# A change to a kernel

A Trainium2 kernel in Tile for eight cores. Each change is traced through the code before it is run; then its result is given, and at the end why.

## The inputs

From the reference program:

~~~python
kernel_name = 'mk_prb_d1_jaxref_r8_c0c512'
~~~

The reference program's inputs, by name, type and shape, before any split over the cores:

~~~text
L0_attn_hidden_states: bfloat16 [2, 512, 512]
L0_attn_qkv_w: bfloat16 [12288, 512]
L0_attn_out_w: bfloat16 [512, 4096]
L0_attn_gate_w: bfloat16 [4096, 512]
L0_attn_norm_w: bfloat16 [4096]
L0_ffn_W_base: bfloat16 [512, 512]
L0_ffn_b_base: bfloat16 [512]
L0_ffn_W_router: bfloat16 [8, 512]
L0_ffn_A: bfloat16 [8, 16, 512]
L0_ffn_B: bfloat16 [8, 512, 16]
~~~

## The kernel

This version passes the check below.

~~~python
import ml_dtypes
import numpy as np
from contextlib import ExitStack
import concourse.bass as bass
from concourse import mybir
F32 = mybir.dt.float32
BF16 = mybir.dt.bfloat16
AF = mybir.ActivationFunctionType
ALU = mybir.AluOpType
GROUPS = [list(range(8))]
ALL = ("core_a", "core_b", "hbm")
PIECES = [
    (0, (0, 1, 2, 3), 0, 512),
    (1, (0,), 0, 512),
    (1, (1,), 0, 512),
    (1, (2,), 0, 512),
    (1, (3,), 0, 256),
    (1, (3,), 256, 512),
]
ZP = [(0, (0, 1, 2, 3)), (1, (0, 1))]
def input_shard_spec():
    return {
        "L0_attn_qkv_w": (ALL, None),
        "L0_attn_gate_w": (ALL, None),
        "L0_attn_out_w": (None, ALL),
        "L0_attn_norm_w": (ALL,),
    }
def _slopes():
    h = np.arange(32, dtype=np.float64) + 1.0
    base = 1.0 / 2.0 ** (8.0 / 32)
    factor = 1.0 - 1 / (31 + 1e-05) + 1e-05
    return (base**h) * factor
def _tables():
    sl = _slopes().reshape(8, 1, 4, 1)
    t = np.arange(128)
    d = (t[None, :] - t[:, None])[None, :, None, :]
    dm = (np.exp(-sl * np.maximum(d, 0)) * (d >= 0)).reshape(8, 128, 512)
    qd = np.broadcast_to(np.exp(-sl * (t + 1.0)), (8, 128, 4, 128)).reshape(8, 128, 512)
    kd = np.exp(-sl[..., 0] * (127.0 - t)[None, :, None])
    kl = np.concatenate([kd, np.broadcast_to(np.exp(-sl[..., 0] * 128.0), (8, 128, 4))], axis=2)
    hi = kl.astype(ml_dtypes.bfloat16)
    lo = kl - hi.astype(np.float64)
    return np.concatenate([dm, qd, hi.astype(np.float64), lo], axis=2).astype(ml_dtypes.bfloat16)
def kernel(tc, ins, outs):
    nc = tc.nc
    x = ins["L0_attn_hidden_states"]
    qkv_w, gate_w = ins["L0_attn_qkv_w"], ins["L0_attn_gate_w"]
    out_w, norm_w = ins["L0_attn_out_w"], ins["L0_attn_norm_w"]
    W_base, b_base = ins["L0_ffn_W_base"], ins["L0_ffn_b_base"]
    W_router, A, B = ins["L0_ffn_W_router"], ins["L0_ffn_A"], ins["L0_ffn_B"]
    out = outs[0]
    table_dram = nc.inline_tensor(_tables(), name="table")
    rp = np.arange(128) % 16
    sel_np = np.zeros((128, 4, 128), ml_dtypes.bfloat16)
    for j in range(4):
        sel_np[np.arange(128), j, 64 + 16 * j + rp] = 1.0
    selx_np = np.zeros((128, 4, 128), ml_dtypes.bfloat16)
    for c in range(4):
        selx_np[np.arange(128), c, 16 * c + rp] = 1.0
        selx_np[np.arange(128), c, 64 + 16 * c + rp] = 1.0
    sel_np = np.concatenate([sel_np[:, 0:2], selx_np], axis=1)
    sel_dram = nc.inline_tensor(sel_np.reshape(128, 768), name="selmat")
    with ExitStack() as ctx:
        cst = ctx.enter_context(tc.tile_pool(name="cst", bufs=1))
        wk = ctx.enter_context(tc.tile_pool(name="wk", bufs=2))
        ps = ctx.enter_context(
            tc.tile_pool(name="ps", bufs=2, space=bass.MemoryType.PSUM)
        )
        ctx.enter_context(tc.manual_schedule())
        BUFS = {"proj": 3, "sc": 2, "at": 2, "misc": 1}
        def psum(shape, dt, tag, name):
            return ps.tile(shape, dt, name=name, tag=tag, bufs=BUFS[tag])
        xt = [cst.tile([128, 512], BF16, name=f"xt{i}") for i in range(4)]
        xt2 = [cst.tile([128, 2, 512], BF16, name=f"xu{i}") for i in range(2)]
        W = cst.tile([128, 4, 4, 384], BF16, name="W")
        gT = cst.tile([128, 4, 512], BF16, name="gT")
        owT = cst.tile([128, 4, 512], BF16, name="owT")
        wbT = cst.tile([128, 4, 512], BF16, name="wbT")
        AT = cst.tile([128, 4, 144], BF16, name="AT")
        TQ = cst.tile([128, 1040], BF16, name="TQ")
        kl = cst.tile([128, 8], F32, name="kl")
        nc.sync.dma_start(out=xt[0][:], in_=x[0, 0:128, :])
        tiny = cst.tile([128, 1], F32, name="tiny")
        warm = cst.tile([128, 512], BF16, name="warm")
        nc.vector.memset(tiny[:], 0.0)
        nc.vector.memset(warm[:], 1.0)
        for j in range(1, 4):
            nc.scalar.dma_start(out=xt[j][:], in_=x[0, 128 * j : 128 * j + 128, :])
        nc.scalar.activation(tiny[:], tiny[:], AF.Silu)
        pid = nc.sync.partition_id()
        for h in range(4):
            nc.sync.dma_start_transpose(W[:, :, h], qkv_w[384 * h : 384 * h + 384, :])
        xo = cst.tile([128, 512], BF16, name="xo")
        sel = cst.tile([128, 6, 128], BF16, name="sel")
        nw = cst.tile([128, 4], BF16, name="nw")
        bb = cst.tile([128, 512], BF16, name="bb")
        wr = cst.tile([16, 512], BF16, name="wr")
        bn = cst.tile([128, 4, 8, 16], BF16, name="bn")
        BT = cst.tile([128, 4, 128], BF16, name="BT")
        def own_loads():
            for b in range(2):
                nc.sync.dma_start(
                    out=xo[64 * b : 64 * b + 64, :],
                    in_=x[b].rearrange("(j s p) c -> s j p c", j=4, s=8)[
                        bass.ds(pid, 1)
                    ].rearrange("s j p c -> (s j) p c"),
                )
        def mid_loads():
            for i in range(2):
                nc.sync.dma_start(
                    out=xt2[i][:],
                    in_=x[1, 256 * i : 256 * i + 256, :].rearrange("(t p) c -> p t c", p=128),
                )
            nc.sync.dma_start(
                out=TQ[:], in_=table_dram[bass.ds(pid, 1)].rearrange("o p c -> (o p) c")
            )
            own_loads()
            with nc.allow_non_contiguous_dma(reason="small"):
                nc.sync.dma_start(out=nw[:], in_=norm_w[:].rearrange("(h p) -> p h", p=128))
            nc.sync.dma_start_transpose(gT[:], gate_w[:, :])
            nc.sync.dma_start_transpose(owT[:], out_w[:, :])
        def bn_loads():
            with nc.allow_non_contiguous_dma(reason="small"):
                for ob in range(4):
                    nc.gpsimd.dma_start(
                        out=bn[:, ob],
                        in_=B[:, 128 * ob : 128 * ob + 128, :].rearrange("e p r -> p e r"),
                    )
        def late_loads():
            nc.gpsimd.memset(wr[:], 0.0)
            nc.gpsimd.dma_start(out=wr[0:8, :], in_=W_router[:, :])
            nc.sync.dma_start(
                out=sel[:], in_=sel_dram[:, :].rearrange("p (a m) -> p a m", a=6)
            )
            with nc.allow_non_contiguous_dma(reason="small"):
                nc.sync.dma_start(
                    out=bb[:],
                    in_=b_base[:].rearrange("(o c) -> o c", o=1).broadcast_to([128, 512]),
                )
            nc.sync.dma_start_transpose(AT[:, :, 0:128], A[:, :, :].rearrange("e r d -> (e r) d"))
            nc.sync.dma_start_transpose(AT[:, :, 128:144], wr[:])
            nc.sync.dma_start_transpose(wbT[:], W_base[:, :])
            nc.sync.dma_start_transpose(BT[:], bn[:].rearrange("p o e r -> p (o e r)"))
        ident = cst.tile([128, 128], BF16, name="ident")
        nc.gpsimd.affine_select(
            out=ident[:], in_=warm[:, 0:128], pattern=[[-1, 128]],
            compare_op=ALU.is_equal, fill=0.0, base=0, channel_multiplier=1,
        )
        mhalf = cst.tile([128, 1], F32, name="mhalf")
        nc.vector.memset(mhalf[:], -0.5)
        pwm = psum([128, 512], F32, "misc", "pwarm")
        NW = 8
        for i in range(NW):
            nc.tensor.matmul(
                pwm[:], warm[:, 0:128], warm[:], start=(i == 0), stop=(i == NW - 1)
            )
        xnT = [cst.tile([128, 4, 512], BF16, name=f"xnT{b}") for b in range(2)]
        xoT = cst.tile([128, 4, 128], BF16, name="xoT")
        def ln_stats(t):
            st = wk.tile([128, 6], F32, name="st", bufs=9)
            mv = wk.tile([128, 2], F32, name="mv", bufs=9)
            nc.vector.bn_stats(st[:], t)
            nc.vector.bn_aggr(mv[:], st[:])
            return mv
        def ln_rstd(mv):
            rs = wk.tile([128, 1], F32, name="rs", bufs=9)
            ve = wk.tile([128, 1], F32, name="ve", bufs=9)
            nc.vector.tensor_scalar(ve[:], mv[:, 1:2], 1e-5, None, op0=ALU.add)
            nc.gpsimd.tensor_tensor(rs[:], ve[:], mhalf[:], op=ALU.pow)
            return mv, rs
        def ln_norm(t, mr):
            mv, rs = mr
            xn = wk.tile([128, 512], BF16, name="xn", bufs=9)
            nc.vector.tensor_scalar(
                xn[:], t, mv[:, 0:1], rs[:], op0=ALU.subtract, op1=ALU.mult
            )
            return xn
        def transp(xn, t):
            for a in range(2):
                pt = psum([128, 2, 128], BF16, "sc", "pt")
                for k in range(2):
                    c = 128 * (2 * a + k)
                    nc.tensor.transpose(pt[:, k], xn[:, c : c + 128], ident[:])
                nc.scalar.copy(xnT[0][:, 2 * a : 2 * a + 2, t : t + 128], pt[:])
        q, v, s_ = {}, {}, {}
        tg = [cst.tile([128, 4, 512], F32, name=f"tg{b}") for b in range(2)]
        def proj_T(b, lhs, dest, func, scale):
            p = psum([128, 512], F32, "proj", "pp")
            for k in range(4):
                nc.tensor.matmul(
                    p[:], lhs(k), xnT[b][:, k], start=(k == 0), stop=(k == 3)
                )
            nc.scalar.activation(dest, p[:], func, scale=scale)
        def proj_v(b, j):
            p = psum([128, 4, 128], F32, "proj", "pv")
            for k in range(4):
                nc.tensor.matmul(
                    p[:], xnT[b][:, k, 128 * j : 128 * j + 128],
                    W[:, k, :, 256:384],
                    start=(k == 0), stop=(k == 3),
                )
            r = cst.tile([128, 4, 128], BF16, name=f"v{b}{j}")
            nc.scalar.activation(r[:], p[:], AF.Silu)
            v[b, j] = r
        KT = {
            (b, i): cst.tile([128, 4, 2, 128], BF16, name=f"K{b}{i}")
            for b in range(2) for i in range(2)
        }
        def kk(b, h, t):
            return KT[b, h // 2][:, t, h % 2]
        def silu_qk(b, h, o, p):
            if o == 0:
                q[b, h] = cst.tile([128, 512], BF16, name=f"q{b}{h}")
                nc.scalar.activation(q[b, h][:], p[:], AF.Silu)
            else:
                nc.scalar.activation(
                    KT[b, h // 2][:, :, h % 2], p[:].rearrange("p (a c) -> p a c", a=4), AF.Silu
                )
        def half_mm(p, h, o, t, w):
            for k in range(4):
                nc.tensor.matmul(
                    p, W[:, k, h, o : o + 128], xnT[0][:, k, t : t + w],
                    start=(k == 0), stop=(k == 3),
                )
        def half_out(p, h, o, c):
            if o == 0:
                if c == 0:
                    q[0, h] = cst.tile([128, 512], BF16, name=f"q0{h}")
                nc.scalar.activation(q[0, h][:, 256 * c : 256 * c + 256], p[:], AF.Silu)
            else:
                nc.scalar.activation(
                    KT[0, h // 2][:, 2 * c : 2 * c + 2, h % 2],
                    p[:].rearrange("p (a c) -> p a c", a=2), AF.Silu,
                )
        def proj_half(h, o, c):
            p = psum([128, 256], F32, "proj", "ph")
            half_mm(p[:], h, o, 256 * c, 256)
            half_out(p, h, o, c)
        def v_head(p, j, h):
            for k in range(4):
                nc.tensor.matmul(
                    p[:, h], xnT[0][:, k, 128 * j : 128 * j + 128], W[:, k, h, 256:384],
                    start=(k == 0), stop=(k == 3),
                )
        def proj_qk(b, h, o):
            p = psum([128, 512], F32, "proj", "pp")
            for k in range(4):
                nc.tensor.matmul(
                    p[:], W[:, k, h, o : o + 128], xnT[b][:, k], start=(k == 0), stop=(k == 3)
                )
            silu_qk(b, h, o, p)
        def proj_q(b, h):
            proj_qk(b, h, 0)
            q_dec(b, h)
        def proj_k(b, h):
            proj_qk(b, h, 128)
        def proj_g(b, h):
            proj_T(
                b, lambda k: gT[:, k, 128 * h : 128 * h + 128], tg[b][:, h], AF.Tanh, 0.5
            )
        def score(b, h):
            p = psum([128, 4, 128], F32, "sc", "psc")
            for t in range(4):
                nc.tensor.matmul(
                    p[:, t], kk(b, h, t), q[b, h][:, 128 * t : 128 * t + 128],
                    start=True, stop=True,
                )
            s = wk.tile([128, 4, 128], BF16, name="s", bufs=8)
            nc.vector.tensor_tensor(
                s[:], p[:],
                TQ[:, 128 * h : 128 * h + 128]
                .rearrange("p (o c) -> p o c", o=1)
                .broadcast_to([128, 4, 128]),
                op=ALU.mult,
            )
            s_[b, h] = s
        kt, vd, qd, KV = {}, {}, {}, {}
        def k_tok(b, i):
            kt[b, i] = cst.tile([128, 6, 128], BF16, name=f"kt{b}{i}")
            nc.sync.dma_start_transpose(
                kt[b, i][:], KT[b, i][:, 0:3].rearrange("p t h c -> p (t h c)")
            )
        def q_dec(b, h):
            qd[b, h] = cst.tile([128, 3, 128], BF16, name=f"qd{b}{h}")
            nc.gpsimd.tensor_tensor(
                qd[b, h][:],
                q[b, h][:, 128:512].rearrange("p (t c) -> p t c", t=3),
                TQ[:, 512 + 128 * h : 640 + 128 * h]
                .rearrange("p (o c) -> p o c", o=1)
                .broadcast_to([128, 3, 128]),
                op=ALU.mult,
            )
        def v_dec(b, j, eng="dve"):
            vd[b, j] = cst.tile([128, 4, 128], BF16, name=f"vd{b}{j}")
            if eng == "pool":
                nc.gpsimd.tensor_tensor(
                    vd[b, j][:], v[b, j][:],
                    kl[:, 0:4].rearrange("p (h o) -> p h o", o=1).broadcast_to([128, 4, 128]),
                    op=ALU.mult,
                )
                return
            for h in range(4):
                nc.vector.tensor_scalar(
                    vd[b, j][:, h], v[b, j][:, h], kl[:, h : h + 1], None, op0=ALU.mult
                )
        def state(b, j):
            p = psum([128, 4, 128], F32, "proj", "pkv")
            for h in range(4):
                nc.tensor.matmul(
                    p[:, h], kt[b, h // 2][:, 2 * j + h % 2], vd[b, j][:, h],
                    start=True, stop=True,
                )
            KV[b, j] = cst.tile([128, 4, 128], BF16, name=f"KV{b}{j}")
            if j == 0:
                nc.scalar.copy(KV[b, j][:], p[:])
                return
            for h in range(4):
                nc.vector.scalar_tensor_tensor(
                    KV[b, j][:, h], KV[b, j - 1][:, h], kl[:, 4 + h : 5 + h], p[:, h],
                    op0=ALU.mult, op1=ALU.add,
                )
        y, sq, pa_ = {}, {}, {}
        def av(b, i, tag="at", hs=(0, 1, 2, 3)):
            n = len(hs)
            pa = psum([128, n, 128], F32, tag, "pa")
            for h in hs:
                ops = [(v[b, i][:, h], s_[b, h][:, i])]
                if i:
                    ops.append((KV[b, i - 1][:, h], qd[b, h][:, i - 1]))
                for m, (lt, rh) in enumerate(ops):
                    nc.tensor.matmul(
                        pa[:, h - hs[0]], lt, rh, start=(m == 0), stop=(m == len(ops) - 1)
                    )
            if hs[0] == 0:
                y[b, i] = wk.tile([128, 4, 128], BF16, name="y", bufs=4)
                sq[b, i] = wk.tile([128, 4, 128], BF16, name="sq", bufs=4)
            hr = slice(hs[0], hs[0] + n)
            nc.vector.scalar_tensor_tensor(
                y[b, i][:, hr], tg[b][:, hr, 128 * i : 128 * i + 128], 1.0, pa[:],
                op0=ALU.add, op1=ALU.mult,
            )
            pa_[b, i, hs[0]] = pa, hr
        pq_ = {}
        def square(b, i, h0=0):
            pa, hr = pa_[b, i, h0]
            nc.scalar.activation(sq[b, i][:, hr], pa[:], AF.Square)
        sa = {}
        def sumh(b, i):
            hf = wk.tile([128, 2, 128], BF16, name="hf", bufs=4)
            nc.vector.tensor_tensor(hf[:], sq[b, i][:, 0:2], sq[b, i][:, 2:4], op=ALU.add)
            sa[b, i] = hf
        def ssq(b, i):
            if i == 0:
                pq_[b] = psum([128, 4], F32, "misc", "pq")
            src = sa.get((b, i))
            n = 4 if src is None else 2
            if src is None:
                src = sq[b, i]
            for h in range(n):
                nc.tensor.matmul(
                    pq_[b][:, i : i + 1], src[:, h], warm[:, 0:1],
                    start=(h == 0), stop=(h == n - 1),
                )
        ow2 = cst.tile([128, 4, 512], BF16, name="ow2")
        nwf = cst.tile([128, 4], F32, name="nwf")
        def prep_ow():
            nc.vector.tensor_scalar(nwf[:], nw[:], 32.0, None, op0=ALU.mult)
            for h in range(4):
                nc.vector.tensor_scalar(
                    ow2[:, h], owT[:, h], nwf[:, h : h + 1], None, op0=ALU.mult
                )
        NE = range(len(PIECES))
        SH = [[128, len(js), hi - lo] for _, js, lo, hi in PIECES]
        po = [cst.tile(SH[e], BF16, name=f"po{e}") for e in NE]
        rc = [cst.tile(SH[e], BF16, name=f"rc{e}") if e else None for e in NE]
        rd = cst.tile([64, 512], BF16, name="rd")
        ev = [cst.tile(SH[e], BF16, name=f"ev{e}") for e in NE]
        zs = [cst.tile([128, len(js)], F32, name=f"zs{z}") for z, (_, js) in enumerate(ZP)]
        zrows = [slice(64 * b + 16 * js[0], 64 * b + 16 * js[-1] + 16) for b, js in ZP]
        zrt = [cst.tile([128, 8], F32, name=f"zr{z}") for z in range(len(ZP))]
        zr = [zrt[z][zrows[z], :] for z in range(len(ZP))]
        def outproj(b, j, c0=0, c1=512, tag="proj", eng="act"):
            for e, (pb, js, lo, hi) in enumerate(PIECES):
                if pb == b and j in js and lo <= c0 and c1 <= hi:
                    break
            p = psum([128, c1 - c0], F32, tag, "po")
            for h in range(4):
                nc.tensor.matmul(
                    p[:], y[b, j][:, h], ow2[:, h, c0:c1], start=(h == 0), stop=(h == 3)
                )
            dst = po[e][:, js.index(j), c0 - lo : c1 - lo]
            if eng == "act":
                nc.scalar.copy(dst, p[:])
            else:
                nc.vector.tensor_copy(dst, p[:])
        base = cst.tile([128, 512], F32, name="base")
        F = {}
        def ffn_b():
            ph = psum([128, 136], F32, "proj", "phl")
            for k in range(4):
                nc.tensor.matmul(ph[:], xoT[:, k], AT[:, k, 0:136], start=(k == 0), stop=(k == 3))
            lg = wk.tile([128, 8], F32, name="lg")
            hh = wk.tile([128, 128], F32, name="hh")
            nc.vector.tensor_copy(lg[:], ph[:, 128:136])
            nc.vector.tensor_copy(hh[:], ph[:, 0:128])
            mx = wk.tile([128, 8], F32, name="mx")
            ix = wk.tile([128, 8], mybir.dt.uint32, name="ix")
            nc.vector.max(out=mx[:], in_=lg[:])
            nc.vector.max_index(out=ix[:], in_max=mx[:], in_values=lg[:])
            ixf = wk.tile([128, 2], F32, name="ixf")
            nc.vector.tensor_copy(ixf[:], ix[:, 0:2])
            df = wk.tile([128, 1], F32, name="df")
            nc.vector.tensor_tensor(df[:], mx[:, 0:1], mx[:, 1:2], op=ALU.subtract)
            th = wk.tile([128, 1], F32, name="th")
            nc.scalar.activation(th[:], df[:], AF.Tanh, scale=0.5)
            io8 = wk.tile([128, 8], F32, name="io8")
            nc.gpsimd.iota(
                io8[:], pattern=[[1, 8]], base=0, channel_multiplier=0,
                allow_small_or_imprecise_dtypes=True,
            )
            xb = wk.tile([128, 512], F32, name="xb")
            nc.gpsimd.tensor_tensor(xb[:], xo[:], bb[:], op=ALU.add)
            F.update(th=th, io8=io8, xb=xb, hh=hh, ixf=ixf)
        def ffn_c():
            w12 = wk.tile([128, 2], F32, name="w12")
            nc.vector.tensor_scalar(w12[:, 0:1], F["th"][:], 1.0, None, op0=ALU.add)
            nc.vector.tensor_scalar(
                w12[:, 1:2], F["th"][:], -1.0, 1.0, op0=ALU.mult, op1=ALU.add
            )
            cb = wk.tile([128, 2, 8], F32, name="cb")
            for i in range(2):
                nc.vector.tensor_scalar(
                    cb[:, i], F["io8"][:], F["ixf"][:, i : i + 1], w12[:, i : i + 1],
                    op0=ALU.is_equal, op1=ALU.mult,
                )
            cmb = wk.tile([128, 8], F32, name="cmb")
            nc.vector.tensor_tensor(cmb[:], cb[:, 0], cb[:, 1], op=ALU.add)
            hw = wk.tile([128, 8, 16], BF16, name="hw")
            nc.vector.tensor_tensor(
                hw[:], F["hh"][:].rearrange("p (e r) -> p e r", e=8),
                cmb[:].rearrange("p (e o) -> p e o", o=1).broadcast_to([128, 8, 16]),
                op=ALU.mult,
            )
            F["hw"] = hw
        def ffn_d():
            pw = psum([128, 128], BF16, "proj", "pw")
            nc.tensor.transpose(pw[:], F["hw"][:].rearrange("p e r -> p (e r)"), ident[:])
            hwT = wk.tile([128, 128], BF16, name="hwT")
            nc.vector.tensor_copy(hwT[:], pw[:])
            pf = psum([128, 512], F32, "proj", "pf")
            for k in range(4):
                nc.tensor.matmul(pf[:], xoT[:, k], wbT[:, k], start=(k == 0), stop=False)
            nc.tensor.matmul(pf[:], hwT[:], BT[:].rearrange("p o c -> p (o c)"), start=False, stop=True)
            nc.vector.tensor_tensor(base[:], pf[:], F["xb"][:], op=ALU.add)
        rr = [cst.tile([128, 1], F32, name=f"rr{b}") for b in range(2)]
        def z_send(z):
            b, js = ZP[z]
            nc.vector.tensor_scalar(
                zs[z][:], pq_[b][:, js[0] : js[-1] + 1], 4096 * 1e-5 / 8, None, op0=ALU.add
            )
            s = SEMS.pop(0)
            inc = cc.remote_dma_broadcast_einops(
                zr[z], zs[z][:], remote_sem=s,
                rearrange="R (S p) j -> S (j p) R", sizes={"p": 16},
            )
            cc.wait_inc(s, inc, acquire=[zr[z]])
        def z_finish(z):
            b, js = ZP[z]
            o = zrows[z]
            ms = wk.tile([128, 1], F32, name="ms")
            nc.vector.tensor_reduce(
                ms[o, :], zr[z], axis=mybir.AxisListType.X, op=ALU.add
            )
            nc.gpsimd.tensor_tensor(rr[b][o, :], ms[o, :], mhalf[o, :], op=ALU.pow)
        zx = cst.tile([128, 2, 4], F32, name="zx")
        zxr = cst.tile([128, 8], F32, name="zxr")
        rrx = cst.tile([128, 1], F32, name="rrx")
        XR = {3: slice(0, 64), 4: slice(64, 128), 5: slice(64, 128)}
        bxt = [cst.tile([128, n, 128 // n], F32, name=f"bx{n}") for n in (1, 2)]
        bx = {3: bxt[0][:, 0], 4: bxt[1][:, 0], 5: bxt[1][:, 1]}
        rx = {
            e: cst.tile([128, (PIECES[e][3] - PIECES[e][2]) // 4], BF16, name=f"rx{e}")
            for e in (3, 4, 5)
        }
        def base_x(n):
            o = 64 * (n - 1)
            r = 96 + 16 * (n - 1)
            for c in range(4):
                nc.sync.dma_start(
                    out=bxt[n - 1][o + 16 * c : o + 16 * c + 16],
                    in_=base[r : r + 16, :].rearrange("p (n c f) -> p n c f", n=n, c=4)[:, :, c],
                )
        def zx_send():
            nc.vector.tensor_scalar(
                zx[:],
                pq_[1][:, 2:4].rearrange("p (j o) -> p j o", o=1).broadcast_to([128, 2, 4]),
                4096 * 1e-5 / 8, None, op0=ALU.add,
            )
            s = SEMS.pop(0)
            inc = cc.remote_dma_broadcast_einops(
                zxr[:], zx[:].rearrange("p j c -> p (j c)"), remote_sem=s,
                rearrange="R (S p) j -> S (j p) R", sizes={"p": 16},
            )
            cc.wait_inc(s, inc, acquire=[zxr[:]])
        def zx_finish():
            ms = wk.tile([128, 1], F32, name="msx")
            nc.vector.tensor_reduce(ms[:], zxr[:], axis=mybir.AxisListType.X, op=ALU.add)
            nc.gpsimd.tensor_tensor(rrx[:], ms[:], mhalf[:], op=ALU.pow)
        def reduce_x(e, tag):
            b, js, c0, c1 = PIECES[e]
            w = (c1 - c0) // 4
            pr = psum([128, w], F32, tag, "prx")
            for c in range(4):
                nc.tensor.matmul(
                    pr[:], sel[:, 2 + c], rc[e][:, 0, w * c : w * c + w],
                    start=(c == 0), stop=(c == 3),
                )
            o = XR[e]
            nc.vector.scalar_tensor_tensor(
                rx[e][o, :], pr[o, :], rrx[o, :], bx[e][o], op0=ALU.mult, op1=ALU.add
            )
        def gather_x(e, eng):
            s = SEMS.pop(0)
            dst = ev[e][:, 0].rearrange("p (c f) -> p c f", c=4)
            inc = cc.remote_dma_broadcast_einops(
                dst, rx[e][XR[e], :], remote_sem=s,
                repeat="R (c p) f -> S (R p) c f", sizes={"p": 16},
            )
            cc.wait_inc(s, inc, acquire=[dst])
            store(e, eng)
        def a2a(e):
            s = SEMS.pop(0)
            inc = cc.remote_dma_broadcast_einops(
                rc[e][:], po[e][:], remote_sem=s,
                rearrange="R (S p) j c -> S (R p) j c", sizes={"p": 16},
            )
            cc.wait_inc(s, inc, acquire=[rc[e][:]])
        res = [cst.tile([128, SH[e][2]], BF16, name=f"res{e}") for e in NE]
        def reduce(e, tag="sc"):
            b, js, c0, c1 = PIECES[e]
            pr = psum([128, c1 - c0], F32, tag, "pr")
            nc.tensor.matmul(pr[:], sel[:, js[0]], rc[e][:, 0], start=True, stop=True)
            lo = 64 * b + 32 * (js[0] // 2)
            o = slice(lo, lo + 32)
            nc.vector.scalar_tensor_tensor(
                res[e][o, :], pr[o, :], rr[b][o, 0:1], base[o, c0:c1],
                op0=ALU.mult, op1=ALU.add,
            )
        def scatter0():
            s = SEMS.pop(0)
            inc = cc.remote_dma_broadcast_einops(
                rd[:], po[0][:], remote_sem=s, op=ALU.add,
                reduce="R (S p) j c -> S (j p) c", sizes={"p": 16},
            )
            cc.wait_inc(s, inc, acquire=[rd[:]], acquire_for_writing=[po[0][:]])
        def reduce0():
            nc.vector.scalar_tensor_tensor(
                res[0][0:64, :], rd[:], rr[0][0:64, 0:1], base[0:64, :],
                op0=ALU.mult, op1=ALU.add,
            )
        def gather(e, eng=None):
            b, js, c0, c1 = PIECES[e]
            r0 = 64 * b + 16 * js[0]
            s = SEMS.pop(0)
            inc = cc.remote_dma_broadcast_einops(
                ev[e][:], res[e][r0 : r0 + 16 * len(js), :], remote_sem=s,
                repeat="R (j p) c -> S (R p) j c", sizes={"p": 16},
            )
            cc.wait_inc(s, inc, acquire=[ev[e][:]])
            if eng is not False:
                store(e, eng)
        def store(e, eng=None):
            b, js, c0, c1 = PIECES[e]
            (eng or nc.sync).dma_start(
                out=out[b, 128 * js[0] : 128 * js[-1] + 128, c0:c1].rearrange(
                    "(j q) c -> q j c", q=128
                ),
                in_=ev[e][:],
            )
        mv = [ln_stats(xt[0][:])]
        rs0 = ln_rstd(mv[0])
        mv.append(ln_stats(xt[1][:]))
        transp(ln_norm(xt[0][:], rs0), 0)
        rs1 = ln_rstd(mv[1])
        pv = [psum([128, 4, 128], F32, "at", "pv") for _ in range(2)]
        p0 = [psum([128, 256], F32, "proj", "ph") for _ in range(2)]
        def first(j, ks):
            t = slice(128 * j, 128 * j + 128)
            for k in ks:
                for o in (0, 128):
                    nc.tensor.matmul(
                        p0[o // 128][:, t], W[:, k, 0, o : o + 128], xnT[0][:, k, t],
                        start=(k == 0), stop=(k == 3),
                    )
                nc.tensor.matmul(
                    pv[j][:, 0], xnT[0][:, k, t], W[:, k, 0, 256:384],
                    start=(k == 0), stop=(k == 3),
                )
        first(0, (0, 1))
        transp(ln_norm(xt[1][:], rs1), 128)
        first(0, (2, 3))
        rs23 = []
        for j in (2, 3):
            mv.append(ln_stats(xt[j][:]))
            rs23.append(ln_rstd(mv[j]))
        for j in (2, 3):
            nc.sync.dma_start_transpose(
                xnT[0][:, :, 128 * j : 128 * j + 128], ln_norm(xt[j][:], rs23[j - 2])[:]
            )
        mid_loads()
        first(1, range(4))
        for o in (0, 128):
            half_out(p0[o // 128], 0, o, 0)
        for h in range(1, 4):
            proj_half(h, 0, 0)
            proj_half(h, 128, 0)
            for j in range(2):
                v_head(pv[j], j, h)
        for j in range(2):
            v[0, j] = cst.tile([128, 4, 128], BF16, name=f"v0{j}")
            nc.scalar.activation(v[0, j][:], pv[j][:], AF.Silu)
        XB = [xt2[0][:, 0], xt2[0][:, 1], xt2[1][:, 0], xt2[1][:, 1]]
        mst = [wk.tile([128, 6], F32, name="st", bufs=9) for _ in XB]
        mmv = [wk.tile([128, 2], F32, name="mv", bufs=9) for _ in XB]
        m, bxn = {}, {}
        def b1_stage(i, a):
            if a == 0:
                nc.vector.bn_stats(mst[i][:], XB[i])
            elif a == 1:
                nc.vector.bn_aggr(mmv[i][:], mst[i][:])
            elif a == 2:
                m[i] = ln_rstd(mmv[i])
            else:
                bxn[i] = ln_norm(XB[i], m[i])
        def b1_transp(i):
            nc.sync.dma_start_transpose(xnT[1][:, :, 128 * i : 128 * i + 128], bxn[i][:])
        for i, a in ((0, 0), (1, 0), (0, 1), (1, 1), (0, 2), (1, 2), (2, 0), (3, 0)):
            b1_stage(i, a)
        proj_half(0, 0, 1)
        proj_half(0, 128, 1)
        for i, a in ((2, 1), (0, 3), (3, 1), (1, 3), (2, 2), (3, 2)):
            b1_stage(i, a)
        nc.vector.tensor_tensor(kl[:], TQ[:, 1024:1032], TQ[:, 1032:1040], op=ALU.add)
        for j in range(2):
            v_dec(0, j, "pool")
        proj_half(1, 0, 1)
        proj_half(1, 128, 1)
        score(0, 0)
        proj_half(2, 0, 1)
        proj_half(2, 128, 1)
        b1_stage(2, 3)
        score(0, 1)
        b1_stage(3, 3)
        k_tok(0, 0)
        proj_half(3, 0, 1)
        proj_half(3, 128, 1)
        k_tok(0, 1)
        for i in range(4):
            b1_transp(i)
        proj_v(0, 2)
        score(0, 2)
        mo = ln_rstd(ln_stats(xo[:]))
        for h in range(4):
            q_dec(0, h)
        bn_loads()
        proj_v(0, 3)
        score(0, 3)
        v_dec(0, 2)
        nc.sync.dma_start_transpose(xoT[:], ln_norm(xo[:], mo)[:])
        prep_ow()
        late_loads()
        proj_g(0, 0)
        proj_g(0, 1)
        state(0, 0)
        proj_g(0, 2)
        state(0, 1)
        proj_g(0, 3)
        av(0, 0)
        av(0, 1)
        state(0, 2)
        square(0, 0)
        square(0, 1)
        outproj(0, 0)
        outproj(0, 1)
        sumh(0, 0)
        sumh(0, 1)
        proj_k(1, 0)
        ssq(0, 0)
        ssq(0, 1)
        proj_k(1, 1)
        k_tok(1, 0)
        av(0, 2)
        square(0, 2)
        proj_k(1, 2)
        av(0, 3)
        square(0, 3)
        proj_k(1, 3)
        k_tok(1, 1)
        sumh(0, 2)
        outproj(0, 2)
        ssq(0, 2)
        sumh(0, 3)
        proj_q(1, 0)
        outproj(0, 3)
        ssq(0, 3)
        proj_q(1, 1)
        score(1, 0)
        seen = cst.tile([1, 8], BF16, name="seen")
        for i, t in enumerate((wbT, BT, xoT, AT, owT, xnT[1], kt[0, 1], kt[1, 1])):
            nc.gpsimd.tensor_copy(seen[:, i : i + 1], t[0:1, 0, 0:1])
        with tc.collective(
            replica_groups=GROUPS, shared_outs=[rd[:], zr[0]], shared_ins=[po[0][:]], sems=2
        ) as cc:
            SEMS = list(cc.sems)
            z_send(0)
            scatter0()
            proj_q(1, 2)
            score(1, 1)
            proj_q(1, 3)
            ffn_b()
            score(1, 2)
            proj_v(1, 0)
            v_dec(1, 0)
            z_finish(0)
            score(1, 3)
            ffn_c()
            proj_v(1, 1)
            v_dec(1, 1)
            proj_g(1, 0)
            state(1, 0)
            proj_g(1, 1)
            ffn_d()
            state(1, 1)
        with tc.collective(
            replica_groups=GROUPS,
            shared_outs=[t[:] for t in rc[1:] + ev + [zxr]] + zr[1:],
            sems=len(ZP) + 2 * len(PIECES) - 1,
        ) as cc:
            SEMS = list(cc.sems)
            reduce0()
            gather(0)
            base_x(1)
            base_x(2)
            proj_g(1, 2)
            proj_g(1, 3)
            av(1, 0)
            av(1, 1)
            square(1, 0)
            square(1, 1)
            proj_v(1, 2)
            outproj(1, 0)
            sumh(1, 0)
            ssq(1, 0)
            ssq(1, 1)
            z_send(1)
            a2a(1)
            v_dec(1, 2)
            proj_v(1, 3)
            z_finish(1)
            state(1, 2)
            av(1, 2)
            square(1, 2)
            outproj(1, 1)
            a2a(2)
            reduce(1, "at")
            gather(1)
            av(1, 3, "sc", (0, 1))
            square(1, 3, 0)
            av(1, 3, "sc", (2, 3))
            square(1, 3, 2)
            outproj(1, 2, 0, 256)
            outproj(1, 2, 256, 512)
            ssq(1, 2)
            ssq(1, 3)
            zx_send()
            a2a(3)
            reduce(2, "at")
            outproj(1, 3, 0, 256)
            a2a(4)
            outproj(1, 3, 256, 512)
            zx_finish()
            a2a(5)
            gather(2, nc.scalar)
            for e in (3, 4, 5):
                reduce_x(e, "at" if e == 5 else "sc")
                gather_x(e, nc.scalar if e == 3 else nc.sync)
~~~

## The check

Each version is built for the chip and then run in the instruction-level simulator with its race detector on. The run must end, and the outputs must be finite and agree with the reference within bounds. A version can fail by a data race, a semaphore race, a deadlock, NaN or inf, wrong values, a read of memory that it has not written, or a refusal by the build. The simulator fills memory that was never written with NaN and refuses most reads of bytes that still belong to an earlier tile. Tile gives a tile its slot at its first write; tiles of one tag take their slots in the order in which the code first writes them, while other ready work may be reordered; a deadlock over slots is found when the kernel is built.

## Change 1, to the kernel above

~~~diff
--- before.py
+++ after.py
@@ -395,6 +395,16 @@
                 nc.vector.tensor_copy(dst, p[:])
         base = cst.tile([128, 512], F32, name="base")
         F = {}
+        io8 = wk.tile([128, 8], F32, name="io8")
+        nc.gpsimd.iota(
+            io8[:], pattern=[[1, 8]], base=0, channel_multiplier=0,
+            allow_small_or_imprecise_dtypes=True,
+        )
+        F["io8"] = io8
+        def xb_load():
+            xb = wk.tile([128, 512], F32, name="xb")
+            nc.gpsimd.tensor_tensor(xb[:], xo[:], bb[:], op=ALU.add)
+            F["xb"] = xb
         def ffn_b():
             ph = psum([128, 136], F32, "proj", "phl")
             for k in range(4):
@@ -413,14 +423,7 @@
             nc.vector.tensor_tensor(df[:], mx[:, 0:1], mx[:, 1:2], op=ALU.subtract)
             th = wk.tile([128, 1], F32, name="th")
             nc.scalar.activation(th[:], df[:], AF.Tanh, scale=0.5)
-            io8 = wk.tile([128, 8], F32, name="io8")
-            nc.gpsimd.iota(
-                io8[:], pattern=[[1, 8]], base=0, channel_multiplier=0,
-                allow_small_or_imprecise_dtypes=True,
-            )
-            xb = wk.tile([128, 512], F32, name="xb")
-            nc.gpsimd.tensor_tensor(xb[:], xo[:], bb[:], op=ALU.add)
-            F.update(th=th, io8=io8, xb=xb, hh=hh, ixf=ixf)
+            F.update(th=th, hh=hh, ixf=ixf)
         def ffn_c():
             w12 = wk.tile([128, 2], F32, name="w12")
             nc.vector.tensor_scalar(w12[:, 0:1], F["th"][:], 1.0, None, op0=ALU.add)
@@ -634,23 +637,25 @@
                 bxn[i] = ln_norm(XB[i], m[i])
         def b1_transp(i):
             nc.sync.dma_start_transpose(xnT[1][:, :, 128 * i : 128 * i + 128], bxn[i][:])
-        for i, a in ((0, 0), (1, 0), (0, 1), (1, 1), (0, 2), (1, 2), (2, 0), (3, 0)):
-            b1_stage(i, a)
+        def b1_stages(*st):
+            for i, a in st:
+                b1_stage(i, a)
+        b1_stages((0, 0), (1, 0))
+        nc.vector.tensor_tensor(kl[:], TQ[:, 1024:1032], TQ[:, 1032:1040], op=ALU.add)
+        b1_stages((0, 1), (1, 1), (0, 2), (1, 2))
+        for j in range(2):
+            v_dec(0, j, "pool")
+        b1_stages((2, 0), (3, 0))
         proj_half(0, 0, 1)
         proj_half(0, 128, 1)
-        for i, a in ((2, 1), (0, 3), (3, 1), (1, 3), (2, 2), (3, 2)):
-            b1_stage(i, a)
-        nc.vector.tensor_tensor(kl[:], TQ[:, 1024:1032], TQ[:, 1032:1040], op=ALU.add)
-        for j in range(2):
-            v_dec(0, j, "pool")
+        b1_stages((2, 1), (0, 3), (3, 1), (1, 3), (2, 2), (3, 2))
         proj_half(1, 0, 1)
         proj_half(1, 128, 1)
         score(0, 0)
         proj_half(2, 0, 1)
         proj_half(2, 128, 1)
-        b1_stage(2, 3)
         score(0, 1)
-        b1_stage(3, 3)
+        b1_stages((2, 3), (3, 3))
         k_tok(0, 0)
         proj_half(3, 0, 1)
         proj_half(3, 128, 1)
@@ -659,24 +664,25 @@
             b1_transp(i)
         proj_v(0, 2)
         score(0, 2)
-        mo = ln_rstd(ln_stats(xo[:]))
         for h in range(4):
             q_dec(0, h)
+        proj_g(0, 0)
+        score(0, 3)
+        prep_ow()
+        mo = ln_rstd(ln_stats(xo[:]))
         bn_loads()
-        proj_v(0, 3)
-        score(0, 3)
-        v_dec(0, 2)
-        nc.sync.dma_start_transpose(xoT[:], ln_norm(xo[:], mo)[:])
-        prep_ow()
-        late_loads()
-        proj_g(0, 0)
         proj_g(0, 1)
+        proj_g(0, 2)
         state(0, 0)
-        proj_g(0, 2)
-        state(0, 1)
         proj_g(0, 3)
         av(0, 0)
         av(0, 1)
+        state(0, 1)
+        nc.sync.dma_start_transpose(xoT[:], ln_norm(xo[:], mo)[:])
+        late_loads()
+        xb_load()
+        proj_v(0, 3)
+        v_dec(0, 2)
         state(0, 2)
         square(0, 0)
         square(0, 1)
@@ -719,18 +725,17 @@
             proj_q(1, 3)
             ffn_b()
             score(1, 2)
+            ffn_c()
             proj_v(1, 0)
             v_dec(1, 0)
             z_finish(0)
             score(1, 3)
-            ffn_c()
             proj_v(1, 1)
             v_dec(1, 1)
+            ffn_d()
+            state(1, 0)
             proj_g(1, 0)
-            state(1, 0)
             proj_g(1, 1)
-            ffn_d()
-            state(1, 1)
         with tc.collective(
             replica_groups=GROUPS,
             shared_outs=[t[:] for t in rc[1:] + ev + [zxr]] + zr[1:],
@@ -741,6 +746,7 @@
             gather(0)
             base_x(1)
             base_x(2)
+            state(1, 1)
             proj_g(1, 2)
             proj_g(1, 3)
             av(1, 0)
@@ -756,10 +762,10 @@
             a2a(1)
             v_dec(1, 2)
             proj_v(1, 3)
-            z_finish(1)
             state(1, 2)
             av(1, 2)
             square(1, 2)
+            z_finish(1)
             outproj(1, 1)
             a2a(2)
             reduce(1, "at")
~~~

### Trace

1. The hunks in order.
 - H1/H2: the `io8` tile and its iota leave `ffn_b` and are emitted once, before the first `ln_stats`. `xb` gets its own function `xb_load`. `ffn_b` keeps `th`, `hh`, `ixf`.
 - H3: the batch-1 norm stages are regrouped. The `kl` add and `v_dec(0, j, "pool")` move up among them, and `b1_stage(2, 3)` moves after `score(0, 1)`.
 - H4: `proj_g(0, *)`, `prep_ow` and `av(0, 0/1)` move up. `state(0, 1)`, the `xoT` transpose, `late_loads`, `proj_v(0, 3)` and `v_dec(0, 2)` move down. PSUM tags touched are proj, sc and at.
 - H5: in the first collective `ffn_c` and `ffn_d` move up; `state(1, 0)` lands after `ffn_d`.
 - H6: `state(1, 1)` moves into the second collective.
 - H7: `z_finish(1)` moves after `square(1, 2)`.

2. H1, names. `ffn_c` reads `F["th"]`, `F["io8"]`, `F["ixf"]`, `F["hh"]`; `ffn_d` reads `F["xb"]`, `F["hw"]`. `F["io8"] = io8` runs at definition, and `F.update(th=th, hh=hh, ixf=ixf)` does not remove it. `xb_load()` is called once, long before `ffn_d`. Every key is set before its read.

3. H1, slots. Could a longer-lived `io8` or `xb` be overwritten? Each is allocated exactly once, in tags of `wk` with `bufs=2` that nothing else names. Sizes are the old ones, 32 and 2048 bytes per partition, so the space is unchanged. The iota stays on GpSimd with an SBUF output.

4. H1, `xb` operands. `xo` is loaded by `own_loads()` inside `mid_loads()`; `bb` is loaded in `late_loads()`. The new order is `late_loads()` then `xb_load()`, so both writers precede the read in the code and Tile supplies the DMA waits. Had it been called before `late_loads` it would have read unwritten bytes; it is not. Can GpSimd stall for ever there? It waits for the `bb` DMA on the sync queue, which sits behind the `xoT` transpose, which waits for `ln_norm(xo[:], mo)` on VectorE, whose `rs` comes from a GpSimd pow emitted earlier. The `wr` memset and DMA, which the `AT[:, :, 128:144]` transpose needs, also precede the xb add on GpSimd. No cycle.

5. H3, `kl` early. It reads `TQ[:, 1024:1032]` and `TQ[:, 1032:1040]`; TQ is [128, 1040] and is loaded in `mid_loads()`, called before `first(1, range(4))`. `v_dec(0, j, "pool")` reads `v[0, j]`, written by the two Silu activations just above the stages. VectorE now waits earlier for TQ, but the TQ load depends only on earlier sync-queue entries, whose `ln_norm` work for batch 0 is already ahead on VectorE.

6. H3, stage order by hand. Tile 0: (0,0), (0,1), (0,2), (0,3). Tile 2: (2,0) before the half projections, then (2,1), (2,2), and (2,3) after `score(0, 1)`. Tile 3 likewise. Each `m[i]` and `mmv[i]` is written before use, and all `bxn[i]` exist before `b1_transp(i)`. Tags st, mv, rs, ve and xn see four xt tiles, four XB tiles and one xo: nine at `bufs=9`, so no slot is recycled.

7. H4, gates and heads. `proj_g(0, 0)` needs `gT`, transposed in `mid_loads`, and all of `xnT[0]`, complete by then. `prep_ow` needs `nw` and `owT`, both from `mid_loads`. `av(0, 0)` and `av(0, 1)` follow all four `proj_g(0, *)`, so `tg[0][:, hr]` is complete, and follow all four scores and `q_dec`.

8. H4, does `av(0, 1)` before `state(0, 1)` read a missing state? For i = 1 it uses `KV[b, i - 1]`, that is `KV[0, 0]`, from `state(0, 0)`, which precedes it. `KV[0, 1]` is first wanted by `state(0, 2)` and `av(0, 2)`, both after `state(0, 1)`. `state(0, 0)` and `state(0, 1)` use `vd[0, 0]`, `vd[0, 1]` from H3; `state(0, 2)` uses `vd[0, 2]`, made directly ahead from `v[0, 2]`. `v[0, 3]` is read only by `av(0, 3)`, later.

9. PSUM slots. Tag at has two: the `pv` pair is freed by its Silu activations, then `pa(0,0)` and `pa(0,1)` fill both until `square(0, 0)` and `square(0, 1)`. Between them now lie `state(0, 1)`, `proj_v(0, 3)` and `state(0, 2)`, all in tag proj; nothing asks for a third at slot. The next is `av(0, 2)`, after the squares. Each proj tile is consumed inside the function that allocates it, so three slots rotate. The bank total stays 3+2+2+1 = 8.

10. H4, transposes against remote writes. The Trainium skill's page on debugging hangs warns of crossbar transposes in flight beside remote writes. `late_loads` is later, but still before `k_tok(1, 0)` and `k_tok(1, 1)`, and the `seen` copies still read `wbT`, `BT`, `xoT`, `AT` and `kt[1, 1]` before the collective opens. No transpose DMA moved inside a collective; `ffn_d`'s `nc.tensor.transpose` is a TensorE instruction.

11. H5. `ffn_c` after `score(1, 2)` follows `ffn_b`. `ffn_d` follows `ffn_c`, reads `xoT`, `wbT`, `BT`, `F["xb"]` and writes `base`, which `reduce0` and `base_x` read in the next collective. `state(1, 0)` has `vd[1, 0]` and `kt[1, *]`. Its tile follows `pf` in tag proj, freed by the `base` add.

12. H6. `state(1, 1)` reads `KV[1, 0]`, `vd[1, 1]`, `kt[1, *]`, all private tiles absent from `shared_outs`. `KV[1, 1]` is read by `state(1, 2)` and `av(1, 2)`, later. On VectorE it follows `reduce0`, which depends only on the earlier scatter; peers need nothing of this state to complete it.

13. H7. `rr[1]` is first read by `reduce(1, "at")`, after `outproj(1, 1)` and `a2a(2)`; `z_finish(1)` still precedes it. Its wait is on `z_send(1)`, which every core issues earlier. The `pa(1,2)` slot is freed by `square(1, 2)`, so the `pr` tile in tag at is obtainable. Semaphores in the second block: gather 0, z 1, five a2a, gathers 1 and 2, zx, three gather_x = 13, and 2 + 12 − 1 = 13.

14. Weighing. No arithmetic changes, and every moved read stays behind its writer. The riskiest new access is the `xb` read of `bb`, closed by `late_loads()` standing directly before `xb_load()`; next is `av(0, 1)` ahead of `state(0, 1)`, closed by its use of `KV[0, 0]`. What remains is how builder code not printed treats the new timing around the collectives. The forecast is a pass.

Verdict before the run: it passes the check (chance of passing: 90 in 100).

### Result

The version passed the check.

## Why change 1 passed

A near version read memory that it had not written, or went out of bounds:

~~~text
concourse.bass_interp.WorkerFailure: Worker process crashed during simulation: 1 (exit code 1), 2 (exit code 1), 3 (exit code 1), 4 (exit code 1), 5 (exit code 1), 6 (exit code 1), 7 (exit code 1), 8 (exit code 1)
Worker 1 raised RuntimeError: Attempt to read data for sbuf tensor bb_136 (id: 24) accessed memory that's uninitialized
(The other workers' errors are in this exception's `raised`, and on stderr.)
~~~

From that version to this one:

~~~diff
--- before.py
+++ after.py
@@ -672,5 +672,4 @@
         mo = ln_rstd(ln_stats(xo[:]))
         bn_loads()
-        xb_load()
         proj_g(0, 1)
         proj_g(0, 2)
@@ -682,4 +681,5 @@
         nc.sync.dma_start_transpose(xoT[:], ln_norm(xo[:], mo)[:])
         late_loads()
+        xb_load()
         proj_v(0, 3)
         v_dec(0, 2)
~~~

`xb_load()` adds `xo[:]` and `bb[:]`. `bb` has one writer, the `b_base` DMA inside `late_loads()`. In the earlier kernel the add stood in `ffn_b()`, far behind that load; moving it out of `ffn_b` makes its place depend on one call.

The rule comes from the code and the message together: the read is ordered behind a write only if the write is emitted first. Here `late_loads()` stands directly before `xb_load()`, so the load of `bb` is already recorded and the add waits for it.

The near version calls `xb_load()` after `bn_loads()`, ahead of `late_loads()`. The add then finds no earlier write, and the run stops with "sbuf tensor bb_136 (id: 24) accessed memory that's uninitialized". The two versions differ only in that call's place. `xo` was safe in both, since `own_loads()` runs inside `mid_loads()`.

The other reorderings keep writer before reader: `av(0, 1)` uses `KV[0, 0]`, written by `state(0, 0)` before it, and `KV[0, 1]` is first wanted by `state(0, 2)`.

The trace in hindsight. The forecast was right. Step 4 decided it, and named the failure of the near version: "Had it been called before `late_loads` it would have read unwritten bytes".

Step 9 is false in "Each proj tile is consumed inside the function that allocates it": the two `p0` tiles of tag proj are allocated at top level and consumed through `half_out`.

Step 12 is false in "`reduce0`, which depends only on the earlier scatter": it also reads `rr[0]`, from `z_finish(0)`, and `base`, from `ffn_d()`. Both are emitted earlier, so the conclusion holds.

The pass settles, for the simulator, the doubt in step 14 about timing around the collectives. It says nothing of the transposes on a chip (not run).

To carry over. When an operation is hoisted out of a helper, find the call that loads each of its operands and check that this call is emitted before the new position; here `bb` comes only from `late_loads()`.
